# A change to a kernel

A Trainium2 kernel in Tile for eight cores. Each change is traced through the code before it is run; then its result is given, and at the end why.

## The inputs

From the reference program:

~~~python
kernel_name = 'mk_adj_resnorm_d4_adj_512_a36b6e'
~~~

The reference program's inputs, by name, type and shape, before any split over the cores:

~~~text
x: bfloat16 [2708, 512]
adj: bfloat16 [2708, 2708]
L1_gnn_W_sa: bfloat16 [512, 512]
L1_gnn_a_sa: bfloat16 [1, 1024]
L1_gnn_W_gcnb: bfloat16 [512, 512]
L1_gnn_b_gcnb: bfloat16 [512]
L1_gnn_Wa: bfloat16 [1, 1024]
L1_gnn_ba: bfloat16 [1]
L1_gnn_Wb: bfloat16 [1, 1024]
L1_gnn_bb: bfloat16 [1]
L2_gnn_weight: bfloat16 [4, 512, 512]
L3_gnn_W: bfloat16 [512, 512]
L3_gnn_b: bfloat16 [512]
~~~

## The kernel

This version passes the check below.

~~~python
import concourse.bass as bass
import concourse.tile as tile
from concourse import mybir
from concourse.expressions import smin
from concourse.masks import make_identity
BF = mybir.dt.bfloat16
F32 = mybir.dt.float32
AL = mybir.AluOpType
AF = mybir.ActivationFunctionType
GROUPS = [list(range(8))]
N = 2708
D = 512
NT = 22
R = 340
TG = ((0, 8), (8, 8), (16, 5))
MS = (128, 128, 84)
CO = (0, 128, 256)
KP = [128] * 21 + [20]
TGF = (tuple(range(0, 8)), tuple(range(8, 16)), tuple(range(16, 22)))
WX = 514
def input_shard_spec():
    return {}
def kernel(tc, ins, outs):
    nc = tc.nc
    x, adj, out = ins["x"], ins["adj"], outs[0]
    pe, act, dve, pool_e = nc.tensor, nc.scalar, nc.vector, nc.gpsimd
    from contextlib import ExitStack
    with ExitStack() as st:
        big = st.enter_context(tc.sbuf_pool(name="big", bufs=1))
        wts = st.enter_context(tc.sbuf_pool(name="wts", bufs=1))
        mid = st.enter_context(tc.sbuf_pool(name="mid", bufs=1))
        tmp = st.enter_context(tc.sbuf_pool(name="tmp", bufs=2))
        sml = st.enter_context(tc.sbuf_pool(name="sml", bufs=4))
        stx = ExitStack()
        stp = stx.enter_context(tc.sbuf_pool(name="stp", bufs=1))
        pid = nc.sync.partition_id()
        rows_main = adj[0:2688, :].rearrange("(t q l) c -> q t l c", q=8, l=16)
        xrows = x[0:2688, :].rearrange("(t q l) c -> q t l c", q=8, l=16)
        last0 = 2688 + smin(pid * 4, 16)
        AT = big.tile([128, NT, R], BF, name="AT")
        X0 = big.tile([128, NT, D], BF, name="X0", tag="B0")
        An = [stp.tile([128, N], BF, name=f"An{k}") for k in range(3)]
        xo = [stp.tile([128, D], BF, name=f"xo{k}") for k in range(3)]
        def load_A(k):
            t0, n = TG[k]
            nc.sync.dma_start(
                out=An[k][0 : 16 * n, :],
                in_=rows_main[bass.ds(pid, 1), t0 : t0 + n].rearrange("q t l c -> (q t) l c"),
            )
            if k == 2:
                nc.sync.dma_start(out=An[2][80:84, :], in_=adj[bass.ds(last0, 4), :])
        def load_X(g):
            t0, n = TG[g]
            nc.sync.dma_start(
                out=X0[:, t0 : t0 + n, :],
                in_=x[t0 * 128 : (t0 + n) * 128, :].rearrange("(t p) d -> p t d", p=128),
            )
            if g == 2:
                nc.sync.dma_start(out=X0[0:20, 21, :], in_=x[2688:2708, :])
        load_A(0)
        load_A(1)
        load_X(0)
        load_A(2)
        load_X(1)
        load_X(2)
        for k in range(3):
            t0, n = TG[k]
            nc.sync.dma_start(
                out=xo[k][0 : 16 * n, :],
                in_=xrows[bass.ds(pid, 1), t0 : t0 + n].rearrange("q t l c -> (q t) l c"),
            )
        nc.sync.dma_start(out=xo[2][80:84, :], in_=x[bass.ds(last0, 4), :])
        def load_w(name, src, pool=None):
            t = (pool or wts).tile([128, 4, D], BF, name=name)
            nc.sync.dma_start(out=t[:], in_=src.rearrange("(b p) o -> p b o", p=128))
            return t
        Wsa = load_w("Wsa", ins["L1_gnn_W_sa"][:, :])
        ar = wts.tile([8, 128], BF, name="ar")
        nc.sync.dma_start(out=ar[:], in_=ins["L1_gnn_a_sa"][:, :].rearrange("o (b p) -> (o b) p", p=128))
        wr = wts.tile([16, 128], BF, name="wr")
        nc.sync.dma_start(out=wr[0:8, :], in_=ins["L1_gnn_Wa"][:, :].rearrange("o (b p) -> (o b) p", p=128))
        nc.sync.dma_start(out=wr[8:16, :], in_=ins["L1_gnn_Wb"][:, :].rearrange("o (b p) -> (o b) p", p=128))
        bab = wts.tile([128, 2], BF, name="bab")
        nc.sync.dma_start(out=bab[:, 0:1], in_=ins["L1_gnn_ba"][:].partition_broadcast(128))
        nc.sync.dma_start(out=bab[:, 1:2], in_=ins["L1_gnn_bb"][:].partition_broadcast(128))
        Wg = load_w("Wg", ins["L1_gnn_W_gcnb"][:, :])
        bg = wts.tile([128, D], BF, name="bg")
        nc.sync.dma_start(out=bg[:], in_=ins["L1_gnn_b_gcnb"][:].partition_broadcast(128))
        b3 = wts.tile([128, D], BF, name="b3")
        nc.sync.dma_start(out=b3[:], in_=ins["L3_gnn_b"][:].partition_broadcast(128))
        ident = wts.tile([128, 128], BF, name="ident")
        make_identity(nc, ident[:])
        ones = wts.tile([128, 128], BF, name="ones")
        dve.memset(ones[:], 1.0)
        onesf = wts.tile([128, 128], F32, name="onesf")
        dve.memset(onesf[:], 1.0)
        identf = wts.tile([128, 128], F32, name="identf")
        dve.tensor_copy(identf[:], ident[:])
        mhalf = wts.tile([128, 2], F32, name="mhalf")
        dve.memset(mhalf[:, 0:1], -0.5)
        dve.memset(mhalf[:, 1:2], 0.5)
        MN = big.tile([128, NT, R], BF, name="MN")
        INC = big.tile([128, NT, R], BF, name="INC", tag="IE")
        def rows3(k):
            return CO[k], CO[k] + MS[k]
        sedge = []
        with tc.psum_pool(name="p0", bufs=1) as p0:
            trp = [None] * 3
            ysum = [p0.tile([128, D], F32, name=f"y{k}") for k in range(3)]
            urow = None
            def prep(k):
                M = MS[k]
                c0, c1 = rows3(k)
                cnt = sml.tile([128, 1], F32, name="cnt")
                junk = stp.tile([128, N], BF, name="junk", bufs=1)
                dve.tensor_scalar(junk[:M], An[k][:M, :], 0.0, None, op0=AL.is_gt, op1=AL.add, accum_out=cnt[:M])
                rt = sml.tile([128, 1], F32, name="rt")
                pool_e.tensor_tensor(rt[:M], cnt[:M], mhalf[:M, 1:2], op=AL.pow)
                s = sml.tile([128, 1], F32, name="s")
                dve.tensor_scalar(rt[:M], rt[:M], 1e-12, None, op0=AL.max)
                dve.reciprocal(s[:M], rt[:M])
                dg = tmp.tile([128, 128], BF, name="dg")
                dve.tensor_scalar(dg[:M, :M], ident[:M, :M], s[:M], None, op0=AL.mult)
                sb_ps = p0.tile([128, 128], F32, name="sbps", tag="sbp")
                pe.matmul(sb_ps[:, :M], ones[:M, :], dg[:M, :M], start=True, stop=True)
                sb = tmp.tile([128, 128], BF, name="sb")
                dve.tensor_copy(sb[:, :M], sb_ps[:, :M])
                for g, ts in enumerate(TGF):
                    pt = p0.tile([128, 8, 128], BF, name="pt", tag="tr", bufs=3)
                    for i, t in enumerate(ts):
                        w = KP[t]
                        pe.transpose(pt[:w, i, :M], An[k][:M, t * 128 : t * 128 + w], ident[:M, :M])
                    t0 = ts[0]
                    n = TG[g][1]
                    act.activation(AT[:, t0 : t0 + n, c0:c1], pt[:, :n, :M], AF.Copy)
                    if g == 2:
                        act.activation(AT[0:20, 21, c0:c1], pt[:20, 5, :M], AF.Copy)
                    mg = stp.tile([128, 8, 128], BF, name="mg", bufs=2)
                    regs = [(slice(0, 128), slice(t0, t0 + n), slice(0, n))]
                    if g == 2:
                        regs.append((slice(0, 20), slice(21, 22), slice(5, 6)))
                    for ps_, ts_, ms_ in regs:
                        nn = ts_.stop - ts_.start
                        np_ = ps_.stop
                        dve.tensor_scalar(mg[ps_, ms_, :M], AT[ps_, ts_, c0:c1], 0.0, None, op0=AL.is_gt)
                        dve.tensor_tensor(
                            mg[ps_, ms_, :M], mg[ps_, ms_, :M],
                            sb[:np_, :M].unsqueeze(1).to_broadcast([np_, nn, M]), op=AL.mult)
                        dve.tensor_tensor(INC[ps_, ts_, c0:c1], mg[ps_, ms_, :M], AT[ps_, ts_, c0:c1], op=AL.add)
                sa = sml.tile([128, 1], F32, name="sa")
                junk2 = stp.tile([128, N], BF, name="junk2", tag="junk", bufs=1)
                act.activation(junk2[:M], An[k][:M, :], AF.Copy, accum_out=sa[:M])
                ed = sml.tile([128, 1], F32, name="ed")
                dve.scalar_tensor_tensor(ed[:M], cnt[:M], s[:M], sa[:M], op0=AL.mult, op1=AL.add)
                red = sml.tile([128, 1], F32, name="red")
                dve.reciprocal(red[:M], ed[:M])
                return red
            def mm_l0(k, ts):
                c0, c1 = rows3(k)
                M = MS[k]
                for t in ts:
                    pe.matmul(ysum[k][:M, :], INC[: KP[t], t, c0:c1], X0[: KP[t], t, :], start=(t == 0), stop=(t == 21))
            red = [prep(0), prep(1), prep(2)]
            for g in range(3):
                for k in (0, 1):
                    mm_l0(k, TGF[g])
            mm_l0(2, range(22))
            va_ps = p0.tile([128, 24], BF, name="vaps", tag="sbp")
            pe.transpose(va_ps[:, 0:8], ar[:, :], ident[:8, :8])
            va = wts.tile([128, 24], BF, name="va")
            dve.tensor_copy(va[:, 0:8], va_ps[:, 0:8])
            va_ps2 = p0.tile([128, 16], BF, name="vaps2", tag="sbp")
            pe.transpose(va_ps2[:, 0:16], wr[:, :], ident[:16, :16])
            dve.tensor_copy(va[:, 8:24], va_ps2[:, 0:16])
            WsaT = stp.tile([128, 4, D], BF, name="WsaT")
            for ob in range(4):
                pt = p0.tile([128, 8, 128], BF, name="ptw", tag="tr", bufs=3)
                for ib in range(4):
                    pe.transpose(pt[:, ib, :], Wsa[:, ib, ob * 128 : ob * 128 + 128], ident[:])
                act.activation(WsaT[:, ob, :], pt[:, 0:4, :].rearrange("p a b -> p (a b)"), AF.Copy)
            ul = wts.tile([128, 2, D], F32, name="ul")
            for side in range(2):
                up = p0.tile([128, D], F32, name="up", tag="sbp")
                for ob in range(4):
                    ab = tmp.tile([128, 128], BF, name="ab")
                    dve.tensor_scalar(ab[:], ones[:], va[:, side * 4 + ob : side * 4 + ob + 1], None, op0=AL.mult)
                    pe.matmul(up[:], ab[:], WsaT[:, ob, :], start=(ob == 0), stop=(ob == 3))
                act.activation(ul[:, side, :], up[:], AF.Copy)
            def layernorm(h, M, outap):
                bs = sml.tile([128, 6], F32, name="bs")
                dve.bn_stats(bs[:M], h[:M])
                mv = sml.tile([128, 2], F32, name="mv")
                dve.bn_aggr(mv[:M], bs[:M])
                ve = sml.tile([128, 2], F32, name="ve")
                dve.tensor_scalar(ve[:M, 0:1], mv[:M, 1:2], 1e-5, None, op0=AL.add)
                pool_e.tensor_tensor(ve[:M, 1:2], ve[:M, 0:1], mhalf[:M, 0:1], op=AL.pow)
                dve.tensor_scalar(outap, h[:M], mv[:M, 0:1], ve[:M, 1:2], op0=AL.subtract, op1=AL.mult)
            def send(cc, sem, X, src, k, a, b):
                t0, n = TG[k]
                inc = cc.remote_dma_broadcast_einops(
                    X[:, t0 : t0 + n, a:b], src[0 : 16 * n, a:b], remote_sem=sem,
                    repeat="R (t l) d -> S (R l) t d", sizes={"t": n})
                if k == 2:
                    inc += cc.remote_dma_broadcast_einops(
                        X[0:32, 21, a:b], src[80:84, a:b], remote_sem=sem, repeat="R p d -> S (R p) d")
                return inc
            def recv(cc, sem, inc, X, k, a, b):
                t0, n = TG[k]
                acq = [X[:, t0 : t0 + n, a:b]]
                if k == 2:
                    acq.append(X[0:32, 21, a:b])
                cc.wait_inc(sem, inc, acquire=acq)
            X1f = big.tile([128, NT, WX // 2], F32, name="X1", tag="B1")
            X1 = X1f[:].bitcast(BF)
            x1f = [mid.tile([128, WX // 2], F32, name=f"x1_{k}") for k in range(3)]
            x1 = [t[:].bitcast(BF) for t in x1f]
            sl = []
            with tc.collective(replica_groups=GROUPS, shared_outs=[X1f[:]], sems=3) as cc:
                incs = []
                for k in range(3):
                    M = MS[k]
                    h = tmp.tile([128, D], F32, name="h")
                    dve.scalar_tensor_tensor(h[:M], ysum[k][:M, :], red[k][:M], xo[k][:M], op0=AL.mult, op1=AL.add)
                    layernorm(h, M, x1[k][:M, 0:D])
                    jk = tmp.tile([128, D], BF, name="jk", bufs=1)
                    dve.scalar_tensor_tensor(jk[:M], x1[k][:M, 0:D], 1.0, ul[:M, 1, :], op0=AL.mult, op1=AL.mult,
                                             accum_out=x1f[k][:M, D // 2 : WX // 2])
                    incs.append(send(cc, cc.sems[k], X1f, x1f[k], k, 0, WX // 2))
                    slk = sml.tile([128, 1], F32, name="slk")
                    dve.scalar_tensor_tensor(jk[:M], x1[k][:M, 0:D], 1.0, ul[:M, 0, :], op0=AL.mult, op1=AL.mult,
                                             accum_out=slk[:M])
                    sl.append(slk)
                for k in range(3):
                    recv(cc, cc.sems[k], incs[k], X1f, k, 0, WX // 2)
            for k in range(3):
                c0, c1 = rows3(k)
                dve.tensor_scalar(MN[:, 0:21, c0:c1], AT[:, 0:21, c0:c1], 0.0, None, op0=AL.not_equal)
                dve.tensor_scalar(MN[0:20, 21, c0:c1], AT[0:20, 21, c0:c1], 0.0, None, op0=AL.not_equal)
        stx.close()
        md2 = st.enter_context(tc.sbuf_pool(name="md2", bufs=1, reuse_waits="tile"))
        W2 = [load_w(f"W2_{i}", ins["L2_gnn_weight"][i], md2) for i in range(4)]
        W3 = load_w("W3", ins["L3_gnn_W"][:, :], md2)
        ps = st.enter_context(tc.psum_pool(name="ps", bufs=1))
        def nnd_tile(name):
            return ps.tile([128, D], F32, name=name, tag="nnd", bufs=4)
        def transposed(src, k, ncols, evac, name):
            M = MS[k]
            nb = ncols // 128
            pt = ps.tile([128, 4, 128], BF, name="ptt", tag="tr", bufs=1)
            for b in range(nb):
                pe.transpose(pt[:, b, :M], src(b), ident[:M, :M])
            dst = mid.tile([128, 4, 128], BF, name=name, tag=f"xT{k}", bufs=1)
            evac(dst[:, 0:nb, :M], pt[:, 0:nb, :M])
            return dst
        def ev_act(o, i):
            act.activation(o, i, AF.Copy)
        def ev_dve(o, i):
            dve.tensor_copy(o, i)
        def deg_all():
            res = []
            for k in range(3):
                M = MS[k]
                c0, c1 = rows3(k)
                dp = ps.tile([128, 1], F32, name="dp", tag="sm", bufs=1)
                for t in range(22):
                    pe.matmul(dp[:M, :], MN[: KP[t], t, c0:c1], ones[: KP[t], 0:1], start=(t == 0), stop=(t == 21))
                dk = wts.tile([128, 3], F32, name=f"deg{k}")
                dve.tensor_scalar(dk[:M, 0:1], dp[:M, :], 1.0, None, op0=AL.max)
                dve.tensor_scalar(dk[:M, 1:2], dk[:M, 0:1], 1.0, None, op0=AL.add)
                dve.reciprocal(dk[:M, 2:3], dk[:M, 0:1])
                res.append(dk)
            return res
        slp = ps.tile([128, R], F32, name="slp", tag="w", bufs=2)
        for k in range(3):
            M = MS[k]
            c0, c1 = rows3(k)
            dgf = tmp.tile([128, 128], F32, name="dgf")
            dve.tensor_scalar(dgf[:M, :M], identf[:M, :M], sl[k][:M], None, op0=AL.mult)
            pe.matmul(slp[:, c0:c1], onesf[:M, :], dgf[:M, :M], start=True, stop=True)
        slb = mid.tile([128, R], F32, name="slb")
        dve.tensor_copy(slb[:], slp[:])
        x1T = [transposed(lambda b, k=k: x1[k][: MS[k], b * 128 : b * 128 + 128], k, 512, ev_act, f"x1T{k}") for k in range(3)]
        deg = deg_all()
        E = big.tile([128, NT, R], BF, name="E", tag="IE")
        nsr = wts.tile([128, NT], F32, name="nsr")
        psA = [nnd_tile(f"psA{d}") for d in range(4)]
        for g in range(3):
            for d in range(4):
                for t in TGF[g]:
                    pe.matmul(psA[d][:, :R], X1[: KP[t], t, d * 128 : d * 128 + 128], AT[: KP[t], t, :],
                              start=(t == 0), stop=(t == 21))
            t0, n = TG[g]
            dve.tensor_scalar(nsr[:, t0 : t0 + n], X1f[:, t0 : t0 + n, D // 2], -0.01, None, op0=AL.mult)
            if g == 2:
                dve.tensor_scalar(nsr[:20, 21:22], X1f[:20, 21, D // 2 : WX // 2], -0.01, None, op0=AL.mult)
            for t in TGF[g]:
                kp = KP[t]
                lr = tmp.tile([128, R], F32, name="lr", bufs=3)
                dve.tensor_scalar(lr[:kp], slb[:kp], X1f[:kp, t, D // 2 : WX // 2], 0.0, op0=AL.add, op1=AL.max)
                act.activation(E[:kp, t, :], lr[:kp], AF.Exp, scale=-0.99, bias=nsr[:kp, t : t + 1])
                dve.tensor_tensor(E[:kp, t, :], E[:kp, t, :], MN[:kp, t, :], op=AL.mult)
        AxT = mid.tile([128, 4, R], BF, name="AxT")
        for d in range(4):
            (ev_act if d % 2 else ev_dve)(AxT[:, d, :], psA[d][:, :R])
        X2 = big.tile([128, NT, D], BF, name="X2", tag="B0")
        x2 = [mid.tile([128, D], BF, name=f"x2_{k}", tag=f"xr{k}", bufs=2) for k in range(3)]
        with tc.collective(replica_groups=GROUPS, shared_outs=[X2[:]], sems=3) as cc:
            incs = []
            for k in range(3):
                M = MS[k]
                c0, c1 = rows3(k)
                sm = ps.tile([128, 4], F32, name="sma", tag="sm", bufs=1)
                n = 0
                for d in range(4):
                    for lhs, off in ((AxT[:, d, c0:c1], 8 + d), (x1T[k][:, d, :M], 12 + d)):
                        pe.matmul(sm[:M, 0:2], lhs, va[:, off : off + 9 : 8], start=(n == 0), stop=(n == 7))
                        n += 1
                zab = sml.tile([128, 2], F32, name="zab")
                dve.tensor_tensor(zab[:M], sm[:M, 0:2], bab[:M], op=AL.add)
                act.activation(zab[:M], zab[:M], AF.Tanh, scale=0.5)
                att = sml.tile([128, 2], F32, name="att")
                dve.tensor_scalar(att[:M], zab[:M], 0.5, 0.5, op0=AL.mult, op1=AL.add)
                wb = ps.tile([128, D], F32, name="wb", tag="w", bufs=2)
                for d in range(4):
                    pe.matmul(wb[:M, :], AxT[:, d, c0:c1], Wg[:, d, :], start=(d == 0), stop=(d == 3))
                xb = tmp.tile([128, D], F32, name="xb")
                dve.tensor_tensor(xb[:M], wb[:M], bg[:M], op=AL.add)
                act.activation(xb[:M], xb[:M], AF.Copy, scale=att[:M, 1:2])
                psE = nnd_tile(f"psE{k}")
                pEv = psE[:].rearrange("p (a b) -> p a b", a=4)
                for d in range(4):
                    for t in range(22):
                        pe.matmul(pEv[:, d, :M], X1[: KP[t], t, d * 128 : d * 128 + 128], E[: KP[t], t, c0:c1],
                                  start=(t == 0), stop=(t == 21))
                eps = sml.tile([128, 1], F32, name="eps")
                act.activation(eps[:M], sl[k][:M], AF.Exp, scale=0.01)
                sm2 = ps.tile([128, 4], F32, name="smb", tag="sm", bufs=1)
                for t in range(22):
                    pe.matmul(sm2[:M, 0:1], E[: KP[t], t, c0:c1], ones[: KP[t], 0:1], start=(t == 0), stop=(t == 21))
                ra = sml.tile([128, 2], F32, name="ra")
                dve.scalar_tensor_tensor(ra[:M, 0:1], eps[:M], 1e-5, sm2[:M, 0:1], op0=AL.mult, op1=AL.add)
                dve.reciprocal(ra[:M, 1:2], ra[:M, 0:1])
                dve.tensor_tensor(ra[:M, 0:1], ra[:M, 1:2], att[:M, 0:1], op=AL.mult)
                ExT = tmp.tile([128, 4, 128], BF, name="ExT")
                ev_act(ExT[:, 0:2, :M], pEv[:, 0:2, :M])
                ev_dve(ExT[:, 2:4, :M], pEv[:, 2:4, :M])
                wa = ps.tile([128, D], F32, name="wa", tag="w", bufs=2)
                for d in range(4):
                    pe.matmul(wa[:M, :], ExT[:, d, :M], Wsa[:, d, :], start=(d == 0), stop=(d == 3))
                z = tmp.tile([128, D], F32, name="z")
                dve.scalar_tensor_tensor(z[:M], wa[:M], ra[:M, 0:1], xb[:M], op0=AL.mult, op1=AL.add)
                act.activation(z[:M], z[:M], AF.Tanh, scale=0.5)
                x1h = tmp.tile([128, D], F32, name="x1h")
                dve.tensor_scalar(x1h[:M], x1[k][:M, 0:D], 0.5, None, op0=AL.add)
                h = tmp.tile([128, D], F32, name="h")
                dve.scalar_tensor_tensor(h[:M], z[:M], 0.5, x1h[:M], op0=AL.mult, op1=AL.add)
                layernorm(h, M, x2[k][:M])
                incs.append(send(cc, cc.sems[k], X2, x2[k], k, 0, D))
            for k in range(3):
                recv(cc, cc.sems[k], incs[k], X2, k, 0, D)
        x2T = [transposed(lambda b, k=k: x2[k][: MS[k], b * 128 : b * 128 + 128], k, 512, ev_act, f"x2T{k}") for k in range(3)]
        acc = [md2.tile([128, D], F32, name=f"acc{k}") for k in range(3)]
        def wprod(parts, k):
            M = MS[k]
            w = ps.tile([128, D], F32, name="wp", tag="w", bufs=2)
            n = len(parts) * 4
            i = 0
            for lhs, W in parts:
                for d in range(4):
                    pe.matmul(w[:M, :], lhs(d), W[:, d, :], start=(i == 0), stop=(i == n - 1))
                    i += 1
            return w
        def power(Xin, Xout, name, cc, half_deps):
            pT = md2.tile([128, 4, R], BF, name=name + "T", tag="pT", bufs=2)
            prow = [md2.tile([128, D], BF, name=f"{name}r{k}", tag=f"pr{k}", bufs=1) for k in range(3)]
            pss = [nnd_tile(f"{name}s{d}") for d in range(4)]
            if half_deps:
                order = [(d, range(22)) for d in range(4)]
            else:
                order = [(d, [t for g in (0, 1) for t in TGF[g]]) for d in range(4)] + [(d, TGF[2]) for d in range(4)]
            incs = [0, 0]
            for d, ts in order:
                for t in ts:
                    pe.matmul(pss[d][:, :R], Xin[: KP[t], t, d * 128 : d * 128 + 128], AT[: KP[t], t, :],
                              start=(t == 0), stop=(t == 21))
                if 21 not in ts:
                    continue
                (ev_act if d % 2 else ev_dve)(pT[:, d, :], pss[d][:, :R])
                if d % 2:
                    hf = d // 2
                    for k in range(3):
                        M = MS[k]
                        c0, c1 = rows3(k)
                        pt = ps.tile([128, 4, 128], BF, name="ptp", tag="tr", bufs=1)
                        for j in range(2):
                            pe.transpose(pt[:M, j, :], pT[:, hf * 2 + j, c0:c1], ident[:])
                        ev_dve(prow[k][:M, hf * 256 : hf * 256 + 256], pt[:M, 0:2, :].rearrange("p a b -> p (a b)"))
                        incs[hf] += send(cc, cc.sems[hf], Xout, prow[k], k, hf * 256, hf * 256 + 256)
            for hf in range(2):
                a, b = hf * 256, hf * 256 + 256
                cc.wait_inc(cc.sems[hf], incs[hf], acquire=[Xout[:, 0:21, a:b], Xout[0:32, 21, a:b]])
            return pT
        P1 = big.tile([128, NT, D], BF, name="P1", tag="B2")
        with tc.collective(replica_groups=GROUPS, shared_outs=[P1[:]], sems=2) as cc:
            p1T = power(X2, P1, "p1", cc, False)
        for k in range(3):
            M = MS[k]
            c0, c1 = rows3(k)
            w = wprod([(lambda d, k=k, M=M: x2T[k][:, d, :M], W2[0]), (lambda d, c0=c0, c1=c1: p1T[:, d, c0:c1], W2[1])], k)
            dve.tensor_tensor(acc[k][:M], w[:M], x2[k][:M], op=AL.add)
        P2 = big.tile([128, NT, D], BF, name="P2", tag="B1")
        with tc.collective(replica_groups=GROUPS, shared_outs=[P2[:]], sems=2) as cc:
            p2T = power(P1, P2, "p2", cc, True)
        for k in range(3):
            M = MS[k]
            c0, c1 = rows3(k)
            w = wprod([(lambda d, c0=c0, c1=c1: p2T[:, d, c0:c1], W2[2])], k)
            dve.tensor_tensor(acc[k][:M], w[:M], acc[k][:M], op=AL.add)
        X3 = big.tile([128, NT, D], BF, name="X3", tag="B0")
        x3 = [mid.tile([128, D], BF, name=f"x3_{k}", tag=f"xr{k}", bufs=2) for k in range(3)]
        p3T = md2.tile([128, 4, R], BF, name="p3T", tag="pT", bufs=2)
        x3s = []
        with tc.collective(replica_groups=GROUPS, shared_outs=[X3[:]], sems=3) as cc:
            for d in (0, 1):
                pq = nnd_tile(f"p3s{d}")
                for t in range(22):
                    pe.matmul(pq[:, :R], P2[: KP[t], t, d * 128 : d * 128 + 128], AT[: KP[t], t, :], start=(t == 0), stop=(t == 21))
                (ev_act if d % 2 else ev_dve)(p3T[:, d, :], pq[:, :R])
            incs = []
            for k in range(3):
                M = MS[k]
                c0, c1 = rows3(k)
                pq = nnd_tile(f"p3h{k}")
                pv = pq[:].rearrange("p (a b) -> p a b", a=4)
                for d in (2, 3):
                    for t in range(22):
                        pe.matmul(pv[:, d - 2, :M], P2[: KP[t], t, d * 128 : d * 128 + 128], AT[: KP[t], t, c0:c1],
                                  start=(t == 0), stop=(t == 21))
                    (ev_act if d % 2 else ev_dve)(p3T[:, d, c0:c1], pv[:, d - 2, :M])
                w = wprod([(lambda d, c0=c0, c1=c1: p3T[:, d, c0:c1], W2[3])], k)
                h = tmp.tile([128, D], F32, name="h")
                dve.tensor_tensor(h[:M], w[:M], acc[k][:M], op=AL.add)
                layernorm(h, M, x3[k][:M])
                incs.append(send(cc, cc.sems[k], X3, x3[k], k, 0, D))
                xs = mid.tile([128, D], BF, name=f"x3s{k}", tag=f"xT{k}", bufs=1)
                dve.tensor_scalar(xs[:M], x3[k][:M], deg[k][:M, 1:2], None, op0=AL.mult)
                x3s.append(xs)
            for k in range(3):
                recv(cc, cc.sems[k], incs[k], X3, k, 0, D)
        OUT = big.tile([128, NT, D], BF, name="OUT", tag="B2")
        xf = [md2.tile([128, D], BF, name=f"xf{k}", tag=f"pr{k}", bufs=1) for k in range(3)]
        with tc.collective(replica_groups=GROUPS, shared_outs=[OUT[:]], sems=3) as cc:
            l3 = {}
            def l3_mm(k, ts, first, last):
                M = MS[k]
                c0, c1 = rows3(k)
                if first:
                    l3[k] = nnd_tile(f"l3_{k}")
                pv = l3[k][:].rearrange("p (a b) -> p a b", a=4)
                for d in range(4):
                    for t in ts:
                        pe.matmul(pv[:, d, :M], X3[: KP[t], t, d * 128 : d * 128 + 128], AT[: KP[t], t, c0:c1],
                                  start=(first and d == 0 and t == ts[0]), stop=False, skip_group_check=True)
                    if last:
                        pe.matmul(pv[:, d, :M], x3s[k][:M, d * 128 : d * 128 + 128], ident[:M, :M],
                                  start=False, stop=True, skip_group_check=True)
            incs = [None] * 3
            def l3_out(k):
                M = MS[k]
                pv = l3[k][:].rearrange("p (a b) -> p a b", a=4)
                plT = tmp.tile([128, 4, 128], BF, name="plT")
                ev_act(plT[:, 0:2, :M], pv[:, 0:2, :M])
                ev_dve(plT[:, 2:4, :M], pv[:, 2:4, :M])
                w = wprod([(lambda d, M=M: plT[:, d, :M], W3)], k)
                g = tmp.tile([128, D], F32, name="g", tag="z")
                dve.scalar_tensor_tensor(g[:M], w[:M], deg[k][:M, 2:3], b3[:M], op0=AL.mult, op1=AL.add)
                h = tmp.tile([128, D], F32, name="h")
                dve.scalar_tensor_tensor(h[:M], g[:M], 0.0, x3[k][:M], op0=AL.max, op1=AL.add)
                layernorm(h, M, xf[k][:M])
                incs[k] = send(cc, cc.sems[k], OUT, xf[k], k, 0, D)
            g01 = list(TGF[0]) + list(TGF[1])
            l3_mm(0, g01, True, False)
            l3_mm(1, g01, True, False)
            l3_mm(0, TGF[2], False, True)
            l3_out(0)
            l3_mm(1, TGF[2], False, True)
            l3_out(1)
            l3_mm(2, list(range(22)), True, True)
            l3_out(2)
            for k in range(3):
                recv(cc, cc.sems[k], incs[k], OUT, k, 0, D)
                t0, n = TG[k]
                nc.sync.dma_start(out=out[t0 * 128 : (t0 + n) * 128, :].rearrange("(t p) d -> p t d", p=128),
                                  in_=OUT[:, t0 : t0 + n, :])
            nc.sync.dma_start(out=out[2688:2708, :], in_=OUT[0:20, 21, :])
~~~

## The check

Each version is built for the chip and then run in the instruction-level simulator with its race detector on. The run must end, and the outputs must be finite and agree with the reference within bounds. A version can fail by a data race, a semaphore race, a deadlock, NaN or inf, wrong values, a read of memory that it has not written, or a refusal by the build. The simulator fills memory that was never written with NaN and refuses most reads of bytes that still belong to an earlier tile. Tile gives a tile its slot at its first write; tiles of one tag take their slots in the order in which the code first writes them, while other ready work may be reordered; a deadlock over slots is found when the kernel is built. The race detector takes semaphore waits and drains, with what follows from them, as order. Queue order serves between TensorE's matmuls and transposes, except in the row-tile case below; on another engine it does not order a compute instruction's write after an earlier compute instruction's read, whatever the distance. It also counts as data races, when nothing orders them, two engines on one PSUM bank and 32-partition quadrant, reads included; two matmuls from different row tiles of one tiling mode into one bank and quadrant; and two Pool instructions in which different Q7 cores both read or both write the same 16 partitions, the cores being counted from each operand's start partition. A wait on an engine's compute instruction covers its earlier compute instructions. Most reads of SBUF or PSUM bytes last written under another tensor's name are refused, padding included.

## Change 1, to the kernel above

~~~diff
--- before.py
+++ after.py
@@ -15,7 +15,7 @@
 TG = ((0, 8), (8, 8), (16, 5))
 MS = (128, 128, 84)
 CO = (0, 128, 256)
-KP = [128] * 21 + [20]
+KP = [128] * 22
 TGF = (tuple(range(0, 8)), tuple(range(8, 16)), tuple(range(16, 22)))
 WX = 514
 def input_shard_spec():
@@ -31,6 +31,7 @@
         mid = st.enter_context(tc.sbuf_pool(name="mid", bufs=1))
         tmp = st.enter_context(tc.sbuf_pool(name="tmp", bufs=2))
         sml = st.enter_context(tc.sbuf_pool(name="sml", bufs=4))
+        drm = st.enter_context(tc.tile_pool(name="drm", bufs=1, space=bass.MemoryType.DRAM))
         stx = ExitStack()
         stp = stx.enter_context(tc.sbuf_pool(name="stp", bufs=1))
         pid = nc.sync.partition_id()
@@ -49,6 +50,11 @@
             )
             if k == 2:
                 nc.sync.dma_start(out=An[2][80:84, :], in_=adj[bass.ds(last0, 4), :])
+        def zero_tail(X, w):
+            pool_e.memset(X[32:128, 21, :], 0.0)
+        zero_tail(X0, D)
+        pool_e.memset(X0[0:32, 21, :], 0.0)
+        pool_e.memset(AT[:, 21, :], 0.0)
         def load_X(g):
             t0, n = TG[g]
             nc.sync.dma_start(
@@ -57,9 +63,17 @@
             )
             if g == 2:
                 nc.sync.dma_start(out=X0[0:20, 21, :], in_=x[2688:2708, :])
+        def load_w(name, src, pool=None):
+            t = (pool or wts).tile([128, 4, D], BF, name=name)
+            nc.sync.dma_start(out=t[:], in_=src.rearrange("(b p) o -> p b o", p=128))
+            return t
         load_A(0)
         load_A(1)
+        va = wts.tile([128, 24], BF, name="va")
+        for i, nm in enumerate(("L1_gnn_a_sa", "L1_gnn_Wa", "L1_gnn_Wb")):
+            nc.scalar.dma_start(out=va[:, i * 8 : i * 8 + 8], in_=ins[nm][:, :].rearrange("o (b p) -> p (o b)", p=128))
         load_X(0)
+        Wsa = load_w("Wsa", ins["L1_gnn_W_sa"][:, :])
         load_A(2)
         load_X(1)
         load_X(2)
@@ -70,16 +84,6 @@
                 in_=xrows[bass.ds(pid, 1), t0 : t0 + n].rearrange("q t l c -> (q t) l c"),
             )
         nc.sync.dma_start(out=xo[2][80:84, :], in_=x[bass.ds(last0, 4), :])
-        def load_w(name, src, pool=None):
-            t = (pool or wts).tile([128, 4, D], BF, name=name)
-            nc.sync.dma_start(out=t[:], in_=src.rearrange("(b p) o -> p b o", p=128))
-            return t
-        Wsa = load_w("Wsa", ins["L1_gnn_W_sa"][:, :])
-        ar = wts.tile([8, 128], BF, name="ar")
-        nc.sync.dma_start(out=ar[:], in_=ins["L1_gnn_a_sa"][:, :].rearrange("o (b p) -> (o b) p", p=128))
-        wr = wts.tile([16, 128], BF, name="wr")
-        nc.sync.dma_start(out=wr[0:8, :], in_=ins["L1_gnn_Wa"][:, :].rearrange("o (b p) -> (o b) p", p=128))
-        nc.sync.dma_start(out=wr[8:16, :], in_=ins["L1_gnn_Wb"][:, :].rearrange("o (b p) -> (o b) p", p=128))
         bab = wts.tile([128, 2], BF, name="bab")
         nc.sync.dma_start(out=bab[:, 0:1], in_=ins["L1_gnn_ba"][:].partition_broadcast(128))
         nc.sync.dma_start(out=bab[:, 1:2], in_=ins["L1_gnn_bb"][:].partition_broadcast(128))
@@ -92,15 +96,13 @@
         make_identity(nc, ident[:])
         ones = wts.tile([128, 128], BF, name="ones")
         dve.memset(ones[:], 1.0)
-        onesf = wts.tile([128, 128], F32, name="onesf")
-        dve.memset(onesf[:], 1.0)
-        identf = wts.tile([128, 128], F32, name="identf")
-        dve.tensor_copy(identf[:], ident[:])
         mhalf = wts.tile([128, 2], F32, name="mhalf")
         dve.memset(mhalf[:, 0:1], -0.5)
         dve.memset(mhalf[:, 1:2], 0.5)
         MN = big.tile([128, NT, R], BF, name="MN")
         INC = big.tile([128, NT, R], BF, name="INC", tag="IE")
+        SCR = big.tile([128, NT, D], BF, name="SCR", tag="B2")[:].rearrange("p t d -> p (t d)")
+        tail_of = {}
         def rows3(k):
             return CO[k], CO[k] + MS[k]
         sedge = []
@@ -112,7 +114,7 @@
                 M = MS[k]
                 c0, c1 = rows3(k)
                 cnt = sml.tile([128, 1], F32, name="cnt")
-                junk = stp.tile([128, N], BF, name="junk", bufs=1)
+                junk = SCR[:, 0:N]
                 dve.tensor_scalar(junk[:M], An[k][:M, :], 0.0, None, op0=AL.is_gt, op1=AL.add, accum_out=cnt[:M])
                 rt = sml.tile([128, 1], F32, name="rt")
                 pool_e.tensor_tensor(rt[:M], cnt[:M], mhalf[:M, 1:2], op=AL.pow)
@@ -128,7 +130,7 @@
                 for g, ts in enumerate(TGF):
                     pt = p0.tile([128, 8, 128], BF, name="pt", tag="tr", bufs=3)
                     for i, t in enumerate(ts):
-                        w = KP[t]
+                        w = 20 if t == 21 else 128
                         pe.transpose(pt[:w, i, :M], An[k][:M, t * 128 : t * 128 + w], ident[:M, :M])
                     t0 = ts[0]
                     n = TG[g][1]
@@ -136,9 +138,8 @@
                     if g == 2:
                         act.activation(AT[0:20, 21, c0:c1], pt[:20, 5, :M], AF.Copy)
                     mg = stp.tile([128, 8, 128], BF, name="mg", bufs=2)
-                    regs = [(slice(0, 128), slice(t0, t0 + n), slice(0, n))]
-                    if g == 2:
-                        regs.append((slice(0, 20), slice(21, 22), slice(5, 6)))
+                    nn_ = n + (g == 2)
+                    regs = [(slice(0, 128), slice(t0, t0 + nn_), slice(0, nn_))]
                     for ps_, ts_, ms_ in regs:
                         nn = ts_.stop - ts_.start
                         np_ = ps_.stop
@@ -147,8 +148,11 @@
                             mg[ps_, ms_, :M], mg[ps_, ms_, :M],
                             sb[:np_, :M].unsqueeze(1).to_broadcast([np_, nn, M]), op=AL.mult)
                         dve.tensor_tensor(INC[ps_, ts_, c0:c1], mg[ps_, ms_, :M], AT[ps_, ts_, c0:c1], op=AL.add)
+                return cnt, s
+            def edge(k, cnt, s):
+                M = MS[k]
                 sa = sml.tile([128, 1], F32, name="sa")
-                junk2 = stp.tile([128, N], BF, name="junk2", tag="junk", bufs=1)
+                junk2 = SCR[:, N : 2 * N]
                 act.activation(junk2[:M], An[k][:M, :], AF.Copy, accum_out=sa[:M])
                 ed = sml.tile([128, 1], F32, name="ed")
                 dve.scalar_tensor_tensor(ed[:M], cnt[:M], s[:M], sa[:M], op0=AL.mult, op1=AL.add)
@@ -160,32 +164,31 @@
                 M = MS[k]
                 for t in ts:
                     pe.matmul(ysum[k][:M, :], INC[: KP[t], t, c0:c1], X0[: KP[t], t, :], start=(t == 0), stop=(t == 21))
-            red = [prep(0), prep(1), prep(2)]
-            for g in range(3):
-                for k in (0, 1):
-                    mm_l0(k, TGF[g])
-            mm_l0(2, range(22))
-            va_ps = p0.tile([128, 24], BF, name="vaps", tag="sbp")
-            pe.transpose(va_ps[:, 0:8], ar[:, :], ident[:8, :8])
-            va = wts.tile([128, 24], BF, name="va")
-            dve.tensor_copy(va[:, 0:8], va_ps[:, 0:8])
-            va_ps2 = p0.tile([128, 16], BF, name="vaps2", tag="sbp")
-            pe.transpose(va_ps2[:, 0:16], wr[:, :], ident[:16, :16])
-            dve.tensor_copy(va[:, 8:24], va_ps2[:, 0:16])
+            cs = [prep(0), prep(1)]
             WsaT = stp.tile([128, 4, D], BF, name="WsaT")
             for ob in range(4):
                 pt = p0.tile([128, 8, 128], BF, name="ptw", tag="tr", bufs=3)
                 for ib in range(4):
                     pe.transpose(pt[:, ib, :], Wsa[:, ib, ob * 128 : ob * 128 + 128], ident[:])
                 act.activation(WsaT[:, ob, :], pt[:, 0:4, :].rearrange("p a b -> p (a b)"), AF.Copy)
+            ucp = p0.tile([128, 8], F32, name="ucp", tag="sbp")
+            for ib in range(4):
+                for ob in range(4):
+                    pe.matmul(ucp[:, ib : ib + 5 : 4], WsaT[:, ob, ib * 128 : ib * 128 + 128], va[:, ob : ob + 5 : 4],
+                              start=(ob == 0), stop=(ob == 3))
+            uc = sml.tile([128, 8], F32, name="uc", bufs=1)
+            dve.tensor_copy(uc[:], ucp[:])
+            ud = drm.tile([8, 128], F32, name="ud")
+            nc.scalar.dma_start(out=ud[:].rearrange("c p -> p c"), in_=uc[:])
             ul = wts.tile([128, 2, D], F32, name="ul")
-            for side in range(2):
-                up = p0.tile([128, D], F32, name="up", tag="sbp")
-                for ob in range(4):
-                    ab = tmp.tile([128, 128], BF, name="ab")
-                    dve.tensor_scalar(ab[:], ones[:], va[:, side * 4 + ob : side * 4 + ob + 1], None, op0=AL.mult)
-                    pe.matmul(up[:], ab[:], WsaT[:, ob, :], start=(ob == 0), stop=(ob == 3))
-                act.activation(ul[:, side, :], up[:], AF.Copy)
+            nc.scalar.dma_start(out=ul[:].rearrange("p a b -> p (a b)"),
+                                in_=ud[:].rearrange("c p -> (c p)").partition_broadcast(128))
+            cs.append(prep(2))
+            for g in range(3):
+                for k in (0, 1):
+                    mm_l0(k, TGF[g])
+            mm_l0(2, range(22))
+            red = [edge(k, *cs[k]) for k in range(3)]
             def layernorm(h, M, outap):
                 bs = sml.tile([128, 6], F32, name="bs")
                 dve.bn_stats(bs[:M], h[:M])
@@ -214,6 +217,7 @@
             X1 = X1f[:].bitcast(BF)
             x1f = [mid.tile([128, WX // 2], F32, name=f"x1_{k}") for k in range(3)]
             x1 = [t[:].bitcast(BF) for t in x1f]
+            zero_tail(X1f, WX // 2)
             sl = []
             with tc.collective(replica_groups=GROUPS, shared_outs=[X1f[:]], sems=3) as cc:
                 incs = []
@@ -234,13 +238,12 @@
                     recv(cc, cc.sems[k], incs[k], X1f, k, 0, WX // 2)
             for k in range(3):
                 c0, c1 = rows3(k)
-                dve.tensor_scalar(MN[:, 0:21, c0:c1], AT[:, 0:21, c0:c1], 0.0, None, op0=AL.not_equal)
-                dve.tensor_scalar(MN[0:20, 21, c0:c1], AT[0:20, 21, c0:c1], 0.0, None, op0=AL.not_equal)
+                dve.tensor_scalar(MN[:, :, c0:c1], AT[:, :, c0:c1], 0.0, None, op0=AL.not_equal)
         stx.close()
         md2 = st.enter_context(tc.sbuf_pool(name="md2", bufs=1, reuse_waits="tile"))
         W2 = [load_w(f"W2_{i}", ins["L2_gnn_weight"][i], md2) for i in range(4)]
         W3 = load_w("W3", ins["L3_gnn_W"][:, :], md2)
-        ps = st.enter_context(tc.psum_pool(name="ps", bufs=1))
+        ps = st.enter_context(tc.psum_pool(name="ps", bufs=1, reuse_waits="tile"))
         def nnd_tile(name):
             return ps.tile([128, D], F32, name=name, tag="nnd", bufs=4)
         def transposed(src, k, ncols, evac, name):
@@ -257,13 +260,23 @@
         def ev_dve(o, i):
             dve.tensor_copy(o, i)
         def deg_all():
+            tr_ = md2.tile([128, 11, R], BF, name="dtree")
+            for a in range(0, 11, 2):
+                b_ = min(a + 2, 11)
+                dve.tensor_tensor(tr_[:, a:b_, :], MN[:, a:b_, :], MN[:, a + 11 : b_ + 11, :], op=AL.add)
+            n = 11
+            while n > 1:
+                h_ = n // 2
+                for a in range(0, h_, 2):
+                    b_ = min(a + 2, h_)
+                    dve.tensor_tensor(tr_[:, a:b_, :], tr_[:, a:b_, :], tr_[:, n - h_ + a : n - h_ + b_, :], op=AL.add)
+                n -= h_
             res = []
             for k in range(3):
                 M = MS[k]
                 c0, c1 = rows3(k)
                 dp = ps.tile([128, 1], F32, name="dp", tag="sm", bufs=1)
-                for t in range(22):
-                    pe.matmul(dp[:M, :], MN[: KP[t], t, c0:c1], ones[: KP[t], 0:1], start=(t == 0), stop=(t == 21))
+                pe.matmul(dp[:M, :], tr_[:, 0, c0:c1], ones[:, 0:1], start=True, stop=True)
                 dk = wts.tile([128, 3], F32, name=f"deg{k}")
                 dve.tensor_scalar(dk[:M, 0:1], dp[:M, :], 1.0, None, op0=AL.max)
                 dve.tensor_scalar(dk[:M, 1:2], dk[:M, 0:1], 1.0, None, op0=AL.add)
@@ -274,13 +287,17 @@
         for k in range(3):
             M = MS[k]
             c0, c1 = rows3(k)
-            dgf = tmp.tile([128, 128], F32, name="dgf")
-            dve.tensor_scalar(dgf[:M, :M], identf[:M, :M], sl[k][:M], None, op0=AL.mult)
-            pe.matmul(slp[:, c0:c1], onesf[:M, :], dgf[:M, :M], start=True, stop=True)
+            hi = sml.tile([128, 1], BF, name="hi")
+            dve.tensor_copy(hi[:M], sl[k][:M])
+            lo = sml.tile([128, 1], F32, name="lo")
+            dve.tensor_tensor(lo[:M], sl[k][:M], hi[:M], op=AL.subtract)
+            for i, v in enumerate((sl[k], lo)):
+                dgf = tmp.tile([128, 128], BF, name="dgf")
+                dve.tensor_scalar(dgf[:M, :M], ident[:M, :M], v[:M], None, op0=AL.mult)
+                pe.matmul(slp[:, c0:c1], ones[:M, :], dgf[:M, :M], start=(i == 0), stop=(i == 1))
         slb = mid.tile([128, R], F32, name="slb")
         dve.tensor_copy(slb[:], slp[:])
         x1T = [transposed(lambda b, k=k: x1[k][: MS[k], b * 128 : b * 128 + 128], k, 512, ev_act, f"x1T{k}") for k in range(3)]
-        deg = deg_all()
         E = big.tile([128, NT, R], BF, name="E", tag="IE")
         nsr = wts.tile([128, NT], F32, name="nsr")
         psA = [nnd_tile(f"psA{d}") for d in range(4)]
@@ -292,7 +309,7 @@
             t0, n = TG[g]
             dve.tensor_scalar(nsr[:, t0 : t0 + n], X1f[:, t0 : t0 + n, D // 2], -0.01, None, op0=AL.mult)
             if g == 2:
-                dve.tensor_scalar(nsr[:20, 21:22], X1f[:20, 21, D // 2 : WX // 2], -0.01, None, op0=AL.mult)
+                dve.tensor_scalar(nsr[:, 21:22], X1f[:, 21, D // 2 : WX // 2], -0.01, None, op0=AL.mult)
             for t in TGF[g]:
                 kp = KP[t]
                 lr = tmp.tile([128, R], F32, name="lr", bufs=3)
@@ -303,6 +320,7 @@
         for d in range(4):
             (ev_act if d % 2 else ev_dve)(AxT[:, d, :], psA[d][:, :R])
         X2 = big.tile([128, NT, D], BF, name="X2", tag="B0")
+        zero_tail(X2, D)
         x2 = [mid.tile([128, D], BF, name=f"x2_{k}", tag=f"xr{k}", bufs=2) for k in range(3)]
         with tc.collective(replica_groups=GROUPS, shared_outs=[X2[:]], sems=3) as cc:
             incs = []
@@ -401,6 +419,7 @@
                 cc.wait_inc(cc.sems[hf], incs[hf], acquire=[Xout[:, 0:21, a:b], Xout[0:32, 21, a:b]])
             return pT
         P1 = big.tile([128, NT, D], BF, name="P1", tag="B2")
+        zero_tail(P1, D)
         with tc.collective(replica_groups=GROUPS, shared_outs=[P1[:]], sems=2) as cc:
             p1T = power(X2, P1, "p1", cc, False)
         for k in range(3):
@@ -408,7 +427,9 @@
             c0, c1 = rows3(k)
             w = wprod([(lambda d, k=k, M=M: x2T[k][:, d, :M], W2[0]), (lambda d, c0=c0, c1=c1: p1T[:, d, c0:c1], W2[1])], k)
             dve.tensor_tensor(acc[k][:M], w[:M], x2[k][:M], op=AL.add)
+        deg = deg_all()
         P2 = big.tile([128, NT, D], BF, name="P2", tag="B1")
+        zero_tail(P2, D)
         with tc.collective(replica_groups=GROUPS, shared_outs=[P2[:]], sems=2) as cc:
             p2T = power(P1, P2, "p2", cc, True)
         for k in range(3):
@@ -417,6 +438,7 @@
             w = wprod([(lambda d, c0=c0, c1=c1: p2T[:, d, c0:c1], W2[2])], k)
             dve.tensor_tensor(acc[k][:M], w[:M], acc[k][:M], op=AL.add)
         X3 = big.tile([128, NT, D], BF, name="X3", tag="B0")
+        zero_tail(X3, D)
         x3 = [mid.tile([128, D], BF, name=f"x3_{k}", tag=f"xr{k}", bufs=2) for k in range(3)]
         p3T = md2.tile([128, 4, R], BF, name="p3T", tag="pT", bufs=2)
         x3s = []
~~~

### Trace

1. Diff in order.
 - `KP` becomes 22 × 128, so tile 21 contracts over 128 partitions.
 - `drm` is a new DRAM pool.
 - `zero_tail` plus two Pool memsets touch `X0[32:128,21]`, `X0[0:32,21]` and `AT[:,21]`.
 - `load_w`/`Wsa` move earlier. `va` comes by strided DMA, and `ar`, `wr`, `onesf`, `identf` go.
 - `SCR` (tag B2) replaces `junk`/`junk2`. The transpose width is fixed at 20 for t=21, and `regs` is one full-partition region.
 - `edge` is split from `prep`. `ul` now comes from `ucp` → `uc` → DRAM `ud` → broadcast.
 - `zero_tail` is called on X1f, X2, P1, P2 and X3. `MN` is one instruction per k, and `ps` gets `reuse_waits="tile"`.
 - `deg_all` uses the `dtree` sum and is called later. `slp` uses a bf16 hi/lo pair, and `nsr` covers all partitions of tile 21.

2. Does tile 21 with 128 partitions read only written bytes? `AT[:,21,:]` is zeroed whole, then `act.activation(AT[0:20, 21, c0:c1], ...)` fills 20 rows. `X0[0:32,21]` and `X0[32:128,21]` are zeroed, then a DMA fills rows 0 to 19. For X1f, X2, P1, P2 and X3, the send of `src[80:84]` fills 8 × 4 = 32 rows and `zero_tail` fills 32 to 127. Ranks 5 to 7 repeat rows (`smin(pid * 4, 16)`), so rows 20 to 31 are finite. Each meets zero in `AT`, `INC` or `E`.

3. `INC` on tile 21: `AT`=0 gives `is_gt` 0, times `sb` is 0, plus 0. `MN[:, :, c0:c1]` is 0 there. `E` is exp of finite numbers times 0, since `X1f[:,21,256]` is either sent or zeroed. `nsr[:,21:22]` is written on all partitions before the Exp with `kp`=128. The numbers hold.

4. `ucp`: for ib=0, `ucp[:, 0:5:4]` is columns 0 and 4, and `va[:, ob:ob+5:4]` is ob and ob+4. The group over ob=0..3 closes before ib=1 starts. Later starts clear bits over the bank, not data, so columns 0 and 4 survive; ib=3 writes 3 and 7. Column side·4+ib, partition p goes to `ud` row c, flat index side·512+ib·128+p, which matches `ul[:, side, :]`. The DRAM tile carries the write-then-read dependency. The two strided DMAs make 1024 element runs each, far below 65,535 per engine.

5. `slp`: for each k, `start` on i=0 and stop on i=1, one group at a time in disjoint columns. `hi` is bf16 of `sl` and `lo` the remainder; `dgf` from `sl[k]` rounds to the same hi. The fp32 sum restores `sl` closely.

6. `dtree`: 22 → 11 by adding tile a+11, then n=11, h=5 adds rows 6..10 to 0..4, n=6; h=3, n=3; h=1 adds row 2 to row 0, n=2; h=1 adds row 1, n=1. Counts up to 22 are exact in bf16. `MN` has not been replaced by then.

7. `SCR` in tag B2: 11264 columns against 2N = 5416. Its last accessors are the `edge` activations, and P1's first write, `zero_tail(P1)`, comes later in code. Tag order agrees.

8. Space with md2 open, in bytes per partition, rounding each tile to 32.
 - big: 3 × 14976 + 2 × 22528 + 22624 = 112608
 - wts 15168, mid 16480, tmp 25152, sml 2080
 - md2: 20480 + 6144 + 5440 + 3072 + 7488 = 42624

 The sum is 214112, against 208 KiB = 212992. Without rounding it is 212100, which fits. The usable figure is only approximate, and whether small tiles are rounded that way in a pool is not settled by the printed lines. A space refusal stays open but is not established.

9. The new Pool neighbours, in code order:
 `pool_e.memset(X[32:128, 21, :], 0.0)` on X0,
 `pool_e.memset(X0[0:32, 21, :], 0.0)`,
 `pool_e.memset(AT[:, 21, :], 0.0)`.
 All three run on the eight Q7 cores. By the check's rule, cores count from the operand's start partition. In the first, core 0 writes partitions 32–47, core 1 48–63, up to core 5 on 112–127. In the third, core 2 writes 32–47, core 3 48–63, core 7 112–127. Different cores therefore write the same 16 partitions.

10. Is there a wait between them? X0 and `AT` are different tiles with different tags, and these are the first writes of both, so no data or slot dependency joins them. The middle memset covers disjoint partitions 0–31 of X0, so it needs no wait on the first either. The Trainium skill's GPSIMD page says that consecutive Pool instructions are no barrier between cores: a core begins the next instruction once its own share is done. No printed line creates a wait or an explicit drain between them. The rule names the partitions rather than identical bytes (two reads count as well), so distinct tiles do not excuse the pair.

11. Could other order intervene? `load_A` and `load_X` are on the sync queue, and the DMA into `X0[0:20, 21]` waits for the memset of `X0[0:32, 21]` without making Pool wait. Reordering the three memsets still leaves a start-32 and a start-0 instruction. Earlier Pool work (`pow` on `[:M]`) starts at partition 0, so the core map was uniform until now.

12. The later `zero_tail` calls meet Pool `pow` instructions starting at 0. For X1f, the memset depends on nothing computed, so it too may stand beside a start-0 Pool write. X2, P1, P2 and X3 wait for the old slots' accessors, which may order some of those pairs.

13. Weighing: values and initialisation hold. The first pair of memsets with shifted core maps has no closing line among those printed, at the very start of the run. The space sum is a rival that would come earlier, at the build, but it rests on rounding. Forecast: the race detector reports the Pool memset of X0's tail against that of `AT`.

Verdict before the run: it fails with a data race (chance of passing: 32 in 100).

### Result

The version was refused by the build.

~~~text
AssertionError: Memset output 0 (X0_117) accesses 96 partitions starting at partition 32; an SBUF/PSUM operand of a non-DMA instruction must start at partition 0 (up to 128 partitions), 64 (up to 64) or 32 or 96 (up to 32)
~~~

## Trying a fix

The message refuses output 0 of a memset on X0: 96 partitions from partition 32. That is `pool_e.memset(X[32:128, 21, :], 0.0)` in the new `zero_tail`, reached first by `zero_tail(X0, D)`: 128 - 32 = 96, while a start at 32 allows 32. The same line serves X1f, X2, P1, P2 and X3, so all six calls carry the fault. Partitions 32 to 127 still need zeros because `KP` now makes tile 21 contract over 128. Two legal operands cover them: 32 from partition 32 and 64 from partition 64. On Pool these would give the partitions other Q7 cores than the memset of `AT` from partition 0 does. VectorE can write both parts without such cores, and partitions 0 to 31 stay untouched for the sends.

~~~diff
--- before.py
+++ after.py
@@ -52,5 +52,6 @@
                 nc.sync.dma_start(out=An[2][80:84, :], in_=adj[bass.ds(last0, 4), :])
         def zero_tail(X, w):
-            pool_e.memset(X[32:128, 21, :], 0.0)
+            dve.memset(X[32:64, 21, :], 0.0)
+            dve.memset(X[64:128, 21, :], 0.0)
         zero_tail(X0, D)
         pool_e.memset(X0[0:32, 21, :], 0.0)
~~~

Both operands now obey the start rule, and every remaining Pool memset starts at partition 0, so the core maps agree. The zeroed bytes are unchanged and disjoint from the rows sent. The chief risk is space: recounting `tmp` with `lr` in three float32 buffers gives about 27100 bytes, which lifts the total near 214000, above 212992. `dtree` adds 7480 of that. The true limit is unprinted, so a space refusal may have been hidden by the first fault. Chance of passing: 57 in 100.

The patched version was refused by the build.

~~~text
ValueError: Not enough space for pool "md2" with 41.625 kb per partition, max_allocated=0 in MemoryType.SB. There was 38.40625 kb per partition left
Pool allocated at kernel.py:244
~~~

### A second try, on top of the first

The memset refusal is gone, and a second fault that it hid now shows. The message says that pool "md2" needs 41.625 KiB, 42624 bytes, where 38.40625 KiB, 39328 bytes, are left: 3296 too few. Recounted with tiles rounded to 32 bytes, `W2` and `W3` take 20480, `acc` 6144, the two `pT` buffers 5440, the three `pr` tiles 3072 and `dtree` 11 × 340 × 2 = 7480, rounded to 7488. The sum is exactly 42624, and `dtree` is the change's only addition to this pool. A repair has to place it in space already held. Tag IE offers 14960 bytes: `deg_all()` runs after the products with P1, when E has had its last read in the second layer's matmuls. Other big tags hold live data there, or are needed next.

~~~diff
--- before.py
+++ after.py
@@ -262,5 +262,5 @@
             dve.tensor_copy(o, i)
         def deg_all():
-            tr_ = md2.tile([128, 11, R], BF, name="dtree")
+            tr_ = big.tile([128, 11, R], BF, name="dtree", tag="IE")
             for a in range(0, 11, 2):
                 b_ = min(a + 2, 11)
~~~

Without `dtree`, md2 needs 35136 bytes and 4192 of the 39328 stay free. Tag IE keeps its size, since 11 rows are fewer than 22. First writes run INC, E, `dtree` in code order, and the last readers of E come before `deg_all()`, so no slot cycle appears. The tree writes all 11 rows before reading them. What remains is a fault further on, such as in the `ud` round trip or at the memsets beside the collectives. Chance of passing: 76 in 100.

The patched version passed the check.

The pass confirms both edits together: legal zeroing, and space for `dtree` in tag IE; the patched version was not run on a chip. The faults are cured. Given up: Pool does the zeroing of tail rows 32 to 127 no longer, VectorE does, and `dtree` waits for E's readers. "A repair has to place it in space already held" is too strong; freeing 3296 bytes elsewhere would serve. "or are needed next" is false of B0: X2 is dead there, and P2 comes before X3.

## Why change 1 failed

The rule that decides the first case is printed in the message itself: start and partition count of a compute operand are limited together, and only a start at partition 0 may span all 128. Before the change every printed compute operand started at partition 0, so none broke the limit: `KP` ended in 20, so partitions 20 to 127 of tile 21 were never contracted and no memset of a tail was needed.

The second fault follows another rule: the tiles of a pool with different tags, placed without `offset=`, all take space at once, and a pool must fit in what the open pools leave. Before the change md2 held no sum of `MN`, and the count fitted. A tile under a tag of an open pool takes no new space if it is no larger than that tag's slot, and with `bufs=1` its first write then waits for the earlier tile's accessors. That is what the second patch uses.

On a chip. The build refuses this version, so no program exists and nothing reaches a chip.

The trace in hindsight. Step 9 quoted `pool_e.memset(X[32:128, 21, :], 0.0)` and counted its Q7 cores without asking whether 96 partitions may start at 32. Legality was assumed, and the race forecast stood on an instruction the build refuses. The slice alone gives the start and count needed. In the patched version the printed Pool memsets start at partition 0 and VectorE writes the tails, so the pair of step 9 is gone; no run tested it.

Step 8 also miscounts: `tmp` is 27168 bytes, not 25152. The total is then 216128 rounded, or 214140 unrounded, so it exceeds 212992 either way, and step 13 was wrong to say that the space sum rests on rounding. The second run refused md2 for space, and its 41.625 KiB is step 8's rounded 42624, so the tiles are rounded as assumed there. Moving the sum to tag IE takes out 7488 rounded bytes, leaving 208640.

Step 11's "Earlier Pool work" is right only of the version before the change; in the changed code the `pow` work stands after these memsets. Step 4 speaks of two strided DMAs; there are three into `va` and one into `ud`.

To carry over. When a change adds a compute instruction on a partition slice that does not start at 0, check start and count against the limits in the message (32 or 96: at most 32; 64: at most 64; any other start is refused) before looking for races on it.
